# A change to a kernel

A Trainium2 kernel in raw Bass. Each change is traced through the code before it is run; then its result is given, and at the end why.

## The inputs

The reference program's inputs, by name, type and shape:

~~~text
L0_attn_a_x: float32 [32, 256, 128]
L0_attn_a_mu_x: float32 [128]
L0_attn_a_W_x1: float32 [128, 160]
L0_attn_a_W_x2: float32 [128, 5, 32]
L0_attn_a_x_bias: float32 [5, 128]
L0_attn_a_W_r: float32 [128, 64]
L0_attn_a_W_w1: float32 [128, 64]
L0_attn_a_W_w2: float32 [64, 64]
L0_attn_a_b_w2: float32 [64]
L0_attn_a_W_k: float32 [128, 64]
L0_attn_a_W_v: float32 [128, 128]
L0_attn_a_W_g: float32 [128, 128]
L0_attn_a_u: float32 [16, 4]
L0_attn_a_gn_w: float32 [128]
L0_attn_a_gn_b: float32 [128]
L0_attn_a_W_o: float32 [128, 128]
L0_attn_b_wq: float32 [128, 128]
L0_attn_b_bq: float32 [128]
L0_attn_b_wk: float32 [128, 128]
L0_attn_b_bk: float32 [128]
L0_attn_b_wv: float32 [128, 128]
L0_attn_b_bv: float32 [128]
L0_attn_b_wg: float32 [128, 128]
L0_attn_b_bg: float32 [128]
L0_attn_b_wo: float32 [128, 128]
L0_attn_b_bo: float32 [128]
L0_attn_b_wd: float32 [16, 128]
L0_attn_b_bd: float32 [16]
L0_attn_b_gamma: float32 [128]
L0_attn_b_beta: float32 [128]
L0_ffn_router_w: float32 [8, 128]
L0_ffn_w1: float32 [8, 128, 512]
L0_ffn_b1: float32 [8, 512]
L0_ffn_w2: float32 [8, 512, 128]
L0_ffn_b2: float32 [8, 128]
L1_attn_a_A: float32 [128, 128]
L1_attn_a_B_w: float32 [128, 128]
L1_attn_a_C_w: float32 [128, 128]
L1_attn_a_D: float32 [128]
L1_attn_b_Wr: float32 [1024, 128]
L1_attn_b_br: float32 [1024]
L1_attn_b_Wk: float32 [1024, 128]
L1_attn_b_bk: float32 [1024]
L1_attn_b_Wv: float32 [1024, 128]
L1_attn_b_bv: float32 [1024]
L1_attn_b_Wo: float32 [128, 1024]
L1_attn_b_bo: float32 [128]
L1_attn_b_time_decay: float32 [1024]
L1_attn_b_U: float32 [1024]
L1_ffn_w1: float32 [128, 512]
L1_ffn_b1: float32 [512]
L1_ffn_w2: float32 [512, 128]
L1_ffn_b2: float32 [128]
~~~

## The kernel

This version passes the check below. Parts that the changes do not touch are left out, as marked.

~~~python
import concourse.bass as bass
from concourse import mybir
from contextlib import ExitStack
import numpy as np
F32 = mybir.dt.float32
F16 = mybir.dt.float16
BF16 = mybir.dt.bfloat16
U32 = mybir.dt.uint32
ALU = mybir.AluOpType
ACT = mybir.ActivationFunctionType
AX = mybir.AxisListType
P = 128
D = 128
T = 256
B = 32
TOK = B * T
TILES = TOK // P
GT = 4
NG = TILES // GT
GW = GT * P
# ... lines 21 to 26 left out
    k.sb = lambda name, shape, dt=F32: ctx.enter_context(nc.sbuf_tensor(name, shape, dt))
    k.X = k.sb("X", [P, TILES, D])
# ... lines 29 to 42 left out
def layernorm_dve(k, s, dve, g, slot, xn_free, tile=None):
# ... lines 44 to 69 left out
def at_least(eng, sem, v):
    if not (isinstance(v, int) and v <= 0):
        eng.wait_ge(sem, v)
def sems(nc, ctx, stage, names):
    named = {n: ctx.enter_context(nc.semaphore(stage + n)) for n in names.split()}
    def zero():
        with nc.Block() as block:
            @block.gpsimd
            def _(pool):
                runs = []
                for n in sorted(h.num for h in named.values()):
                    if runs and runs[-1].stop == n:
                        runs[-1] = range(runs[-1].start, n + 1)
                    else:
                        runs.append(range(n, n + 1))
                for run in runs:
                    nc.gpsimd.sem_clear(run)
    ctx.callback(zero)
    return named
# ... lines 89 to 94 left out
        block = ctx.enter_context(nc.Block())
        xg = x.rearrange("b (h p) d -> p (b h) d", p=P)
        n = TILES // 4
        half = len(loads) // 2
        @block.sync
        def _(sp):
            nc.sync.dma_start(k.X[:, 0:n, :], xg[:, 0:n, :]).then_inc(s["x"], 16)
            for dst, src in loads[:half]:
                nc.sync.dma_start(dst, src).then_inc(s["w"], 16)
            for q in range(1, 4):
                nc.sync.dma_start(k.X[:, q * n:(q + 1) * n, :], xg[:, q * n:(q + 1) * n, :]).then_inc(x_in, 16)
            sp.wait_ge(s["w"], 16 * len(loads))
            sp.wait_ge(s["x"], 16)
        @block.scalar
        def _(act):
            for dst, src in loads[half:]:
                nc.scalar.dma_start(dst, src).then_inc(s["w"], 16)
        @block.gpsimd
        def _(pool):
            nc.gpsimd.memset(k.neg_half[:], -0.5)
            nc.gpsimd.memset(k.ident[:], 0.0).then_inc(s["zero"], 1)
            pool.wait_ge(s["zero"], 1)
            nc.gpsimd.affine_select(out=k.ident[:], in_=k.ident[:], compare_op=ALU.not_equal, fill=1.0,
                                    base=0, pattern=[[-1, P]], channel_multiplier=1).then_inc(s["ident"], 1)
            pool.wait_ge(s["ident"], 1)
def stage_ffn(nc, k, tag, w1, b1, w2, b2rep, out=None, arrive=None, loads=()):
    HID = w1.shape[1]
    NJ = HID // P
    with ExitStack() as ctx:
        s = sems(nc, ctx, tag, "ln_tick ln_rstd turned xT_ready up_done gelu_done down_done bias_done res_done stored")
        ps = lambda name, shape: ctx.enter_context(nc.psum_tensor(tag + name, shape, F32))
# ... lines 126 to 130 left out
        block = ctx.enter_context(nc.Block())
# ... lines 132 to 135 left out
            def _(sp):
                for a, b in PARTS:
                    sp.wait_ge(s["res_done"], b)
                    nc.sync.dma_start(og[:, a * GT:b * GT, :], k.X[:, a * GT:b * GT, :]).then_inc(s["stored"], 16)
                sp.wait_ge(s["stored"], 16 * len(PARTS))
        if loads:
            @block.sync
            def _(sp):
                begin_loads(nc, arrive, loads)
                sp.wait_ge(arrive, 16 * len(loads))
# ... lines 146 to 156 left out
                nc.vector.tensor_tensor(xg, y[:, slot, :], xg, ALU.add).then_inc(s["res_done"], 1)
# ... lines 158 to 165 left out
        def _(pool):
            layernorm_pool(k, s, pool, 0)
            layernorm_pool(k, s, pool, 1)
            def one(g):
                if g + 2 < NG:
                    layernorm_pool(k, s, pool, g + 2)
                pool.wait_ge(s["ln_tick"], (g + 1) * LN_TICKS)
                xg = k.X[:, bass.ds(g * GT, GT), :]
                nc.gpsimd.tensor_tensor(xg, xg, b2rep[:, None, :].to_broadcast([P, GT, D]), ALU.add).then_inc(s["bias_done"], 1)
            for g in range(0, NG):
                one(g)
# ... lines 177 to 209 left out
        def _(act):
            def evac(g, slot, wait):
                act.wait_ge(s["turned"], g + 1)
                if wait:
                    act.wait_ge(s["up_done"], (g - 1) * NJ)
                nc.scalar.copy(xT[:, slot, :], turn[:, slot, :]).then_inc(s["xT_ready"], 1)
            def gelu(g, slot, wait):
                for j in range(NJ):
                    act.wait_ge(s["up_done"], g * NJ + j + 1)
                    if wait and j == 0:
                        act.wait_ge(s["down_done"], g)
                    nc.scalar.activation(hT[:, j, :], hid[:, j, :], ACT.Gelu, bias=b1[:, j:j + 1]).then_inc(s["gelu_done"], 1)
            evac(0, 0, False)
            for g in range(NG):
                gelu(g, g % 2, g > 0)
                if g + 1 < NG:
                    evac(g + 1, (g + 1) % 2, g > 0)
HA = 16
# ... lines 228 to 230 left out
VQ = VD // 2
def stage_rwkv(nc, k, tag, w, x_in, arrive, loads):
    with ExitStack() as ctx:
# ... lines 234 to 237 left out
        ps = lambda name, shape: ctx.enter_context(nc.psum_tensor(tag + name, shape, F32))
        sb = lambda name, shape, dt=F32: ctx.enter_context(nc.sbuf_tensor(tag + name, shape, dt))
        vp = ps("vp", [P, 2, GW])
# ... lines 241 to 254 left out
        S = sb("S", [P, VQ, 2, T + 1])
# ... lines 256 to 258 left out
        th = sb("th", [P, GW])
# ... lines 260 to 262 left out
        ve = sb("ve", [P, GT * HA])
# ... lines 264 to 284 left out
        at = {name: bank[:, b, :] for name, b in BANK.items()}
# ... lines 286 to 288 left out
        block = ctx.enter_context(nc.Block())
        @block.sync
        def _(sp):
            begin_loads(nc, arrive, loads)
            sp.wait_ge(arrive, 16 * len(loads))
        @block.vector
        def _(dve):
# ... lines 296 to 356 left out
            def gate(p):
                dve.wait_ge(s["th_done"], p + 1)
                at_least(dve, s["z_done"], p - 2)
                nc.vector.scalar_tensor_tensor(out=gg[:, p % 3, :], in0=th[:], scalar=1.0, in1=at["gate"],
                                               op0=ALU.add, op1=ALU.mult).then_inc(s["gg_done"], 1)
# ... lines 362 to 385 left out
                nc.vector.tensor_tensor(z[:], nt[:], gg[:, p % 3, :], ALU.mult).then_inc(s["z_done"], 1)
            def residual(p):
                dve.wait_ge(s["y_done"], p + 1)
                xg = k.X[:, p * GT:(p + 1) * GT, :].rearrange("p a b -> p (a b)")
# ... lines 390 to 468 left out
        def _(pe):
# ... lines 470 to 518 left out
            def decay(p):
                pe.wait_ge(s["tw_out"], p + 1)
                pe.wait_ge(s["dm_done"], 5 * p + 5)
                nc.tensor.matmul(at["w"], lhsT=w["a_ww2"][:], rhs=tw[:], start=True, stop=True).then_inc(s["w_done"], 1)
            def gate(p):
                pe.wait_ge(s["xi_done"], 3 * p + 3)
                nc.tensor.matmul(at["gate"], lhsT=w["a_wg"][:], rhs=xi[:, 4, :], start=True, stop=True).then_inc(s["gate_done"], 1)
# ... lines 526 to 546 left out
            def heads(p):
# ... lines 548 to 555 left out
                for i in range(GT):
                    mm = nc.tensor.matmul(oc[:, i, :], lhsT=cv[:, i * P:(i + 1) * P], rhs=w["a_cent"][:], start=False, stop=True,
                                          skip_group_check=True)
# ... lines 559 to 593 left out
        def _(act):
# ... lines 595 to 624 left out
            def decay(p):
                act.wait_ge(s["w_done"], p + 1)
                at_least(act, s["scan_done"], VD * (p - 1))
                nc.scalar.activation(ew[:], at["w"], ACT.Exp, bias=w["a_bw2"][:, 0:1]).then_inc(s["ew_done"], 1)
                act.wait_ge(s["ew_done"], p + 1)
                nc.scalar.activation(dec[:, p % 2, :], ew[:], ACT.Exp, scale=-1.0).then_inc(s["dec_done"], 1)
            def gate(p):
# ... lines 632 to 639 left out
            def layernorm(p):
# ... lines 641 to 643 left out
                for i in range(GT):
                    mm = nc.scalar.activation(k.xn[:, u, i, :], k.X[:, p * GT + i, :], ACT.Identity, scale=rstd[:, u, i:i + 1],
                                              bias=shift[:, u, i:i + 1])
# ... lines 647 to 677 left out
HB = 16
HG = 4
HD = D // HB
QROWS = 3 * HG * HD
# ... lines 682 to 702 stand in the diff
        ps = lambda name, shape: ctx.enter_context(nc.psum_tensor(tag + name, shape, F32))
        sb = lambda name, shape, dt=F32: ctx.enter_context(nc.sbuf_tensor(tag + name, shape, dt))
# ... lines 705 to 707 left out
        vp = ps("vp", [P, GW])
# ... lines 709 to 711 left out
        hi = sb("hi", [P, NS, 2, GW], F16)
        lo = sb("lo", [P, NS, 2, GW], F16)
# ... lines 714 to 722 stand in the diff
            def turn_pairs(g, slot):
                dve.wait_ge(s["xT_ready"], g + 1)
                nc.vector.tensor_reduce(out=XM[:, bass.ds(g * 2, 2)], in_=two(xT[:, slot, :]), axis=AX.X, op=ALU.add).then_inc(s["sum_done"], 1)
                for j in range(4):
# ... lines 727 to 729 left out
                    nc.vector.scalar_tensor_tensor(out=two(cs[:, j, :]), in0=two(qk[:, j, :]), scalar=w["c_bqk"][:, j:j + 1],
                                                   in1=w["c_tab"][:, j:j + 1, :].to_broadcast([P, 2, T]),
# ... lines 732 to 747 stand in the diff
                at = bass.ds(g * GW, GW)
                pool.wait_ge(s["lo_done"], 2 * g + 2)
# ... lines 750 to 756 stand in the diff
                    nc.gpsimd.tensor_tensor(rot[:, j, :], cs[:, 2 * j, :], cs[:, 2 * j + 1, :], ALU.add).then_inc(s["rot_done"], 1)
                if g > 0:
                    store(g - 1, (g - 1) % NS)
            store(NG - 1, (NG - 1) % NS)
            for q in k_out:
                pool.wait_ge(q, K_OUTS * NG // NS)
        @block.scalar
        def _(act):
# ... lines 765 to 769 left out
            def normalise(g, slot):
                at_least(act, s["turned"], g - 1)
                for i in range(GT):
                    n = g * GT + i
                    mm = nc.scalar.activation(k.xn[:, slot, i, :], k.X[:, n, :], ACT.Identity, scale=k.rstd_all[:, n:n + 1],
                                              bias=k.shift_all[:, n:n + 1])
# ... lines 776 to 790 left out
            nc.scalar.mul(hbg[:], w["c_bg"][:], 0.5).then_inc(s["half"], 1)
            act.wait_ge(s["half"], 1)
# ... lines 793 to 795 left out
            for g in range(NG):
                if g + 1 < NG:
                    evac(g + 1, (g + 1) % 2)
# ... lines 799 to 804 stand in the diff
        def _(pe):
# ... lines 806 to 811 left out
            def project(g, slot):
# ... lines 813 to 816 left out
                        .then_inc(s["qk_done"], 1)
# ... lines 818 to 823 stand in the diff
                m.then_inc(s["v_done"], 1)
# ... lines 825 to 830 left out
        def _(sp):
            def store(g, slot):
# ... lines 833 to 911 stand in the diff
        sb = lambda name, shape, dt=F32: ctx.enter_context(nc.sbuf_tensor(tag + name, shape, dt))
        pa = ps("pa", [P, 2, 2, T])
        pb = ps("pb", [P, 2, 2 * T])
# ... lines 915 to 921 stand in the diff
        Dm = sb("Dm", [P, 2, HB, P])
        Vs = sb("Vs", [P, 2, 2, HB, 32])
        pvs = k.xn[:].rearrange("p s (g i) d -> p (s g) (i d)", i=2)
        rec = sb("rec", [P, HG, HG])
        O = sb("O", [P, 2, HB, HD])
# ... lines 927 to 929 left out
        block = ctx.enter_context(nc.Block())
# ... lines 931 to 935 left out
        def _(sp):
# ... lines 937 to 965 stand in the diff
                    pe.wait_ge(rows_in[u], ROWS_IN * (i + 1))
                at_least(pe, s["max_done"], HB * b + h - 1)
                for qt in range(2):
                    m = nc.tensor.matmul(pa[:, h % 2, qt, :], lhsT=Qm[0:QROWS, u, h, qt * P:(qt + 1) * P], rhs=K[0:QROWS, u, h // HG, :],
                                         start=True, stop=True, skip_group_check=True)
                m.then_inc(s["a_done"], 1)
# ... lines 972 to 977 stand in the diff
            def scores_k(i, u, h):
# ... lines 979 to 981 left out
                at_least(pe, s["exp_done"], HB * b + h - 1)
# ... lines 983 to 985 left out
                m.then_inc(s["b_done"], 1)
# ... lines 987 to 1042 left out
            iteration(NI, 0, tail=True)
            turn_back(B - 1, False)
# ... lines 1045 to 1052 stand in the diff
                dve.wait_ge(s["a_done"], HB * b + h + 1)
                if h == 0:
                    at_least(dve, s["mt_done"], b - 1)
                nc.vector.tensor_reduce(out=M[:, u % 2, 2 * h:2 * h + 2], in_=pa[:, h % 2], axis=AX.X, op=ALU.max).then_inc(s["max_done"], 1)
            def negate(i, u):
                b = i * NB + u
                dve.wait_ge(s["mt_done"], b + 1)
# ... lines 1060 to 1063 left out
                nc.vector.tensor_scalar(MT[:, u % 2, :], misc[0:2 * HB, 0, :], -1.0, None, ALU.mult).then_inc(s["neg_done"], 1)
# ... lines 1065 to 1072 left out
            def statistics(b):
                dve.wait_ge(s["vo_done"], b + 1)
                at_least(dve, s["st"], 2 * b)
                nc.vector.bn_stats(st[:], VO[:, bass.ds(b * 2, 2), :].rearrange("p a q -> p (a q)")).then_inc(s["st"], 1)
                dve.wait_ge(s["st"], 2 * b + 1)
                nc.vector.bn_aggr(mv[:, bass.ds(b, 1), :].rearrange("p o c -> p (o c)"), st[:]).then_inc(s["st"], 1)
            def iteration(i, u, first=False, second=False, last=False, tail=False):
                b = i * NB + u
                for t in range(HB):
                    if not (last or tail):
                        maximum(*nxt(i, u), t)
                    if t == 1 and not tail:
# ... lines 1085 to 1093 stand in the diff
                iteration(0, u, first=(u == 0), second=(u == 1))
            for i in range(1, NI - 1):
# ... lines 1096 to 1098 left out
                iteration(NI - 1, u, last=(u == NB - 1))
            iteration(NI, 0, tail=True)
# ... lines 1101 to 1109 stand in the diff
                if g == 0:
                    at_least(act, s["t_done"], 2 * b)
                nc.scalar.copy(pvs[:, g, :], pv[:, g % 2, 0:T]).then_inc(s["ev_done"], 1)
            def place(b):
                act.wait_ge(s["o_done"], b + 1)
                act.wait_ge(s["vs_done"], b + 1)
                nc.scalar.activation(VO[:, bass.ds(b * 2, 2), :], misc[:, 1:3, :], ACT.Identity, bias=w["c_bv"][:, 0:1]).then_inc(s["vo_done"], 1)
            def iteration(i, u, first=False, last=False):
                b = i * NB + u
                for h in range(HB):
                    act.wait_ge(s["b_done"], HB * b + h + 1)
                    if h % HG == 0:
# ... lines 1122 to 1136 stand in the diff
                for u in range(NB):
                    iteration(i, u)
            for u in range(NB):
                iteration(NI - 1, u, last=(u == NB - 1))
            evac(B - 1, HG - 1)
# ... lines 1142 to 1148 stand in the diff
                    .then_inc(s["vs_done"], 1)
            def iteration(i, u, last=False):
                b = i * NB + u
                for h in range(HB):
# ... lines 1153 to 1155 left out
                    pool.wait_ge(s["exp_done"], HB * b + h + 1)
                    diag = E[:, h % 8, 0:4:3, :]
                    nc.gpsimd.tensor_tensor(diag, diag, Dm[:, u % 2, h:h + 1, :].to_broadcast([P, 2, P]), ALU.mult).then_inc(s["dmul_done"], 1)
# ... lines 1159 to 1165 left out
                iteration(NI - 1, u, last=(u == NB - 1))
# ... lines 1167 to 1173 stand in the diff
        mu = ps("mu", [P, B])
        vr = ps("vr", [P, B])
        y = ps("y", [P, 2, GW])
        dm = sb("dm", [P, B])
        sq = sb("sq", [P, B])
        ve = sb("ve", [P, B])
        rs = sb("rs", [P, B])
        nh = sb("nh", [P, B])
        a = sb("a", [P, B])
        sh = sb("sh", [P, B])
        gate = sb("gate", [P, NS, GW])
        za = sb("za", [P, 2, GW])
        z = sb("z", [P, 2, GW])
        block = ctx.enter_context(nc.Block())
        @block.sync
        def _(sp):
            for g in range(NG):
                at_least(sp, s["z_done"], g - NS + 1)
                nc.sync.dma_start(gate[:, g % NS, :], scr["gate"][:, g * GW:(g + 1) * GW]).then_inc(gin[g % NS], 16)
        @block.tensor
        def _(pe):
            nc.tensor.matmul(mu[:], lhsT=w["c_avg"][:], rhs=mv[:, :, 0], start=True, stop=True).then_inc(s["mm"], 1)
            pe.wait_ge(s["var"], 1)
            nc.tensor.matmul(vr[:], lhsT=w["c_avg"][:], rhs=sq[:], start=True, stop=True).then_inc(s["mm"], 1)
            for g in range(NG):
                pe.wait_ge(s["z_done"], g + 1)
                at_least(pe, s["res_done"], g - 1)
                for i in range(GT):
                    m = nc.tensor.matmul(y[:, g % 2, i * P:(i + 1) * P], lhsT=z[:, g % 2, i * P:(i + 1) * P], rhs=w["c_wo"][:],
                                         start=True, stop=True, skip_group_check=True)
                m.then_inc(s["y_done"], 1)
        @block.vector
        def _(dve):
            dve.wait_ge(s["mm"], 1)
            nc.vector.tensor_tensor(dm[:], mv[:, :, 0], mu[:], ALU.subtract).then_inc(s["dm"], 1)
            dve.wait_ge(s["dm"], 1)
            nc.vector.tensor_tensor(sq[:], dm[:], dm[:], ALU.mult).then_inc(s["sqd"], 1)
            dve.wait_ge(s["sqd"], 1)
            nc.vector.tensor_tensor(sq[:], sq[:], mv[:, :, 1], ALU.add).then_inc(s["var"], 1)
            dve.wait_ge(s["mm"], 2)
            nc.vector.tensor_scalar(ve[:], vr[:], LN_EPS, None, ALU.add).then_inc(s["ve"], 1)
# ... lines 1215 to 1217 left out
            dve.wait_ge(s["ab"], 2)
            nc.vector.tensor_tensor(dm[:], mu[:], a[:], ALU.mult).then_inc(s["ab"], 1)
            dve.wait_ge(s["ab"], 3)
            nc.vector.scalar_tensor_tensor(out=sh[:], in0=sh[:], scalar=0.5, in1=dm[:], op0=ALU.mult, op1=ALU.subtract).then_inc(s["ab"], 1)
            def apply(g):
                dve.wait_ge(s["za_done"], g + 1)
                dve.wait_ge(gin[g % NS], 16 * (g // NS + 1))
                at_least(dve, s["y_done"], g - 1)
# ... lines 1226 to 1231 stand in the diff
            for g in range(1, NG):
# ... lines 1233 to 1235 left out
            dve.wait_ge(s["res_done"], NG)
        @block.gpsimd
        def _(pool):
            nc.gpsimd.memset(nh[:], -0.5).then_inc(s["nh"], 1)
# ... lines 1240 to 1245 stand in the diff
            for g in range(NG):
                at_least(act, s["z_done"], g - 1)
                for b in range(2):
                    at = 2 * g + b
                    mm = nc.scalar.activation(za[:, g % 2, b * T:(b + 1) * T], VO[:, 2 * at:2 * at + 2, :].rearrange("p a q -> p (a q)"),
                                              ACT.Identity, scale=a[:, at:at + 1], bias=sh[:, at:at + 1])
                mm.then_inc(s["za_done"], 1)
# ... lines 1253 to 1256 left out
def stage_wkv(nc, k, tag, w):
# ... lines 1258 to 1263 left out
    NCC = w["b_wk"].shape[1] // GW
    UN = 2 * NCC * 2
    N = NG * UN
    with ExitStack() as ctx:
# ... lines 1268 to 1271 left out
        ps = lambda name, shape: ctx.enter_context(nc.psum_tensor(tag + name, shape, F32))
        sb = lambda name, shape, dt=F32: ctx.enter_context(nc.sbuf_tensor(tag + name, shape, dt))
# ... lines 1274 to 1280 left out
        part = sb("part", [P, 3, 2, T])
# ... lines 1282 to 1289 left out
        at_ = sb("at", [P, 4, GW])
# ... lines 1291 to 1297 left out
        decay = sb("decay", [6, NCC * GW], BF16)
# ... lines 1299 to 1306 left out
        block = ctx.enter_context(nc.Block())
# ... lines 1308 to 1314 left out
        def _(sp):
            sp.wait_ge(s["pre_v"], 6)
            for dst, row in ((ubk[:], 1), (decay[0:3, :], 0), (decay[3:6, :], 2), (brr[:], 3), (bvr[:], 4)):
                nc.sync.dma_start(dst, terms[row:row + 1, :, :]).then_inc(s["pre_dma"], 16)
            sp.wait_ge(s["pre_dma"], 80)
        @block.vector
        def _(dve):
# ... lines 1322 to 1400 left out
            def residual(g):
                dve.wait_ge(s["y_done"], (g + 1) * UN)
                dve.wait_ge(s["bias_done"], g + 1)
                xg = k.X[:, bass.ds(g * GT, GT), :]
                nc.vector.tensor_tensor(xg, y[:], xg, ALU.add).then_inc(s["res_done"], 1)
# ... lines 1406 to 1442 left out
        def _(pool):
# ... lines 1444 to 1461 left out
            def group(g, first):
                for m in range(UN):
# ... lines 1464 to 1466 left out
                    if m == 3:
                        pool.wait_ge(s["ln_tick"], (g + 1) * LN_TICKS)
                        xg = k.X[:, bass.ds(g * GT, GT), :]
# ... lines 1470 to 1478 left out
        def _(pe):
            pe.wait_ge(s["pre_v"], 10)
            pe.wait_ge(s["pre_dma"], 80)
            for wn, cc, delta in FOLDS:
                nc.tensor.matmul(delta, lhsT=mean[:], rhs=w[wn][:, cc * GW:(cc + 1) * GW], start=True, stop=False,
                                 skip_group_check=True)
                nc.tensor.matmul(delta, lhsT=share[:], rhs=ROWS[wn][:, cc * GW:(cc + 1) * GW], start=False, stop=True,
                                 skip_group_check=True).then_inc(s["delta_done"], 1)
# ... lines 1487 to 1498 left out
            def gate(n, m, slot):
# ... lines 1500 to 1578 left out
        def _(act):
# ... lines 1580 to 1595 left out
            def gate(n, m):
# ... lines 1597 to 1613 left out
            def back(n, m):
# ... lines 1615 to 1651 left out
NE = 8
CAP = 2 * T // NE + 1
ROUNDS = -(-CAP // 8)
NJH = 4
QB = 4
NQ = B // QB
SL = NE * CAP
NCH = 5
CH = SL // NCH
QW = QB * CAP
RB = P // NE
def stage_route(nc, k, tag, w, xn_d, val_d, idx_d):
    with ExitStack() as ctx:
        s = sems(nc, ctx, tag, "ln_tick ln_rstd xn_done turned xT_ready logits stored0 stored1 soft exp_done rows work top0 top1 out")
        ps = lambda name, shape: ctx.enter_context(nc.psum_tensor(tag + name, shape, F32))
        sb = lambda name, shape, dt=F32: ctx.enter_context(nc.sbuf_tensor(tag + name, shape, dt))
        turn = ps("turn", [P, 2, GW])
        lg = ps("lg", [P, TILES, NE])
        rows = ps("rows", [P, 2, T])
# ... lines 1671 to 1686 left out
        block = ctx.enter_context(nc.Block())
        @block.sync
        def _(sp):
            for i in range(0, NG // 2):
                for u in range(2):
                    g = i * 2 + u
                    sp.wait_ge(s["xn_done"], (g + 1) * GT)
                    nc.sync.dma_start(xn_d[bass.ds(g * GT, GT), :, :].rearrange("a p d -> p a d"),
                                      k.xn[:, u, :, :]).then_inc(stored[u], 16)
            for u in range(2):
                sp.wait_ge(stored[u], 16 * (NG // 2))
            for r, top in enumerate((s["top0"], s["top1"])):
                sp.wait_ge(top, 3 * ROUNDS)
                nc.sync.dma_start(val_d[r * P:(r + 1) * P, :], val[:, r, 0:CAP]).then_inc(s["out"], 16)
                nc.sync.dma_start(idx_d[r * P:(r + 1) * P, :], idf[:, r, 0:CAP]).then_inc(s["out"], 16)
            sp.wait_ge(s["out"], 64)
# ... lines 1703 to 1774 left out
        def _(pool):
            for i in range(0, NG // 2):
                for u in range(2):
                    g = i * 2 + u
                    pool.wait_ge(s["ln_tick"], (g + 1) * MOMENTS)
                    nc.gpsimd.tensor_tensor(rstd[:, u, :], vareps[:, u, :], k.neg_half[:], ALU.pow).then_inc(s["ln_rstd"], 1)
# ... lines 1781 to 1811 left out
        def _(act):
            def evac(g, slot, wait):
                act.wait_ge(s["turned"], g + 1)
                if wait:
                    act.wait_ge(s["logits"], g - 1)
                nc.scalar.copy(xT[:, slot, :], turn[:, slot, :]).then_inc(s["xT_ready"], 1)
            evac(0, 0, False)
            evac(1, 1, False)
            for i in range(1, NG // 2):
                for u in range(2):
                    evac(i * 2 + u, u, True)
            act.wait_ge(s["soft"], 2)
            nc.scalar.activation(ex[:], dl[:], ACT.Exp).then_inc(s["exp_done"], 1)
def stage_experts(nc, k, tag, w, xn_d, val_d, idx_d, arrive, loads):
    with ExitStack() as ctx:
        s = sems(nc, ctx, tag, "const slots cols_ps cols high low stage0 stage1 onehot misc misc_free up_done gelu_done "
                 "down_done y_done sel_done first_part last_first mid_part last_part ahead root root_done shift_done")
        ps = lambda name, shape: ctx.enter_context(nc.psum_tensor(tag + name, shape, F32))
        sb = lambda name, shape, dt=F32: ctx.enter_context(nc.sbuf_tensor(tag + name, shape, dt))
        misc = ps("misc", [P, 4, 512])
# ... lines 1832 to 1835 left out
        both = sb("both", [B, 2, SL])
        cols = sb("cols", [CH, 2, NCH, B])
# ... lines 1838 to 1842 left out
        xg = sb("xg", [P, 2, NE, QB, CAP])
# ... lines 1844 to 1857 left out
        block = ctx.enter_context(nc.Block())
# ... lines 1859 to 1862 left out
        OUTS = {2: 0, 4: 1, 5: 2, 6: 3}
# ... lines 1864 to 1881 left out
            def load(q, slot):
                if q >= 2:
                    sp.wait_ge(s["misc"], ring["g", q - 2, 7] + 1)
                nc.sync.dma_start(xs[:, slot, :, :], xn_d[bass.ds(q * 2 * QB, 2 * QB), :, :].rearrange("a p d -> p a d"))\
                    .then_inc(stage[slot], 16)
                nc.sync.dma_start(ir[:, slot, :, :].rearrange("p b s -> p (b s)"),
                                  idx_d[bass.ds(q * QB * NE, QB * NE), :].rearrange("r c -> (r c)").partition_broadcast(P))\
                    .then_inc(stage[slot], 16)
# ... lines 1890 to 2041 left out
            nc.vector.tensor_copy(cols[:].rearrange("p i c b -> p (i c b)"), yp[0:CH, 0, 0:2 * NCH * B]).then_inc(s["cols"], 1)
# ... lines 2043 to 2178 left out
    HALF = NG // 2
# ... lines 2180 to 2186 left out
        ps = lambda name, shape: ctx.enter_context(nc.psum_tensor(tag + name, shape, F32))
        sb = lambda name, shape: ctx.enter_context(nc.sbuf_tensor(tag + name, shape, F32))
# ... lines 2189 to 2206 left out
        block = ctx.enter_context(nc.Block())
# ... lines 2208 to 2210 left out
        def _(sp):
            begin_loads(nc, arrive, loads)
            sp.wait_ge(arrive, 16 * len(loads))
# ... lines 2214 to 2226 left out
                nc.vector.tensor_tensor(group(n), y, group(n), ALU.add).then_inc(s["res_done"], 1)
# ... lines 2228 to 2405 left out
    rows = lambda w: c(w.reshape(-1, P, w.shape[-1]).transpose(1, 0, 2))
# ... lines 2407 to 2418 left out
    at = np.arange(P)
    o["b_tri"] = ((at[:, None] < at[None, :]) | (at[None, :] == 0)).astype(np.float32)
    o["b_mask"] = np.stack([at > 0, at >= 0], axis=1).astype(np.float32)
    time = np.stack([at, np.where(at == 0, T - 1, P - 1 + at)])
# ... lines 2423 to 2438 left out
        at = LR * min(i, 3)
# ... lines 2440 to 2458 left out
    rows = cent.reshape(HA, 2, VQ, P).transpose(1, 0, 2, 3)
# ... lines 2460 to 2462 left out
    hh, dd, g = p // (HD * HG), (p // HG) % HD, p % HG
# ... lines 2464 to 2483 left out
    o["c_kaug"] = np.tile(kaug, (1, HG)).astype(np.float16)
# ... lines 2485 to 2504 left out
        scr = retention_scratch(nc)
# ... lines 2506 to 2540 left out
~~~

## The check

Each version is built for the chip and then run in the instruction-level simulator with its race detector on. The run must end, and the outputs must be finite and agree with the reference within bounds. A version can fail by a data race, a semaphore race, a deadlock, NaN or inf, wrong values, a read of memory that it has not written, or a refusal by the build. The simulator fills memory that was never written with NaN and refuses most reads of bytes that still belong to an earlier tile.

## Change 1, to the kernel above

~~~diff
--- before.py
+++ after.py
@@ -682,21 +682,110 @@
 AUG = 5
 KROWS = QROWS + AUG
 NB = 4
+class Decay:
+    BL = B * HB // P
+    HALVES = 2
+    HL = BL // HALVES
+    HBT = B // HALVES
+    HALF = HBT * HB
+    def __init__(self, nc, ctx, tag, w, scr, XM, LD):
+        self.nc, self.w, self.scr, self.XM, self.LD = nc, w, scr, XM, LD
+        self.s = sems(nc, ctx, tag, "pre mm th e ld ldd back full parts r_out")
+        sb = lambda name, shape, dt=F32: ctx.enter_context(nc.sbuf_tensor(tag + name, shape, dt))
+        self.hb = sb("hb", [HB, 1])
+        self.ec = sb("ec", [HB, 1])
+        self.t = sb("t", [HB, B])
+        self.L4 = sb("L4", [P, self.BL])
+        self.full = sb("full", [P, 2, self.HL, P])
+        self.part = sb("part", [P, 4, self.HL, P], F16)
+    def cols(self, half):
+        return slice(half * self.HBT, (half + 1) * self.HBT)
+    def blocks(self, half):
+        return slice(half * self.HL, (half + 1) * self.HL)
+    def constants(self, dve):
+        nc, s = self.nc, self.s
+        nc.vector.memset(self.ec[:], -9 * float(np.log(2.0))).then_inc(s["pre"], 1)
+        nc.vector.tensor_scalar(self.hb[:], self.w["c_bd"][:], 0.5, None, ALU.mult).then_inc(s["pre"], 1)
+    def mean_product(self, pe, half, out):
+        self.nc.tensor.matmul(out, lhsT=self.w["c_wd"][:], rhs=self.XM[:, self.cols(half)], start=True, stop=True, skip_group_check=True)\
+            .then_inc(self.s["mm"], 1)
+    def logs(self, act, half, ps):
+        nc, s = self.nc, self.s
+        t = self.t[:, self.cols(half)]
+        act.wait_ge(s["pre"], 2)
+        act.wait_ge(s["mm"], half + 1)
+        nc.scalar.activation(t, ps, ACT.Tanh, scale=0.5 / T, bias=self.hb[:, 0:1]).then_inc(s["th"], 1)
+        act.wait_ge(s["th"], half + 1)
+        nc.scalar.activation(t, t, ACT.Exp, scale=-4 * float(np.log(2.0)), bias=self.ec[:, 0:1]).then_inc(s["e"], 1)
+        act.wait_ge(s["e"], half + 1)
+        nc.scalar.activation(t, t, ACT.Ln, scale=-1.0, bias=1.0).then_inc(s["ld"], 1)
+    def logs_out(self, sp, half):
+        sp.wait_ge(self.s["ld"], half + 1)
+        self.nc.sync.dma_start(self.scr["ld"][self.cols(half), :].rearrange("b h -> h b"), self.t[:, self.cols(half)],
+                               allow_slow_non_contiguous=True).then_inc(self.s["ldd"], 16)
+    def logs_back(self, sp, half):
+        nc, s = self.nc, self.s
+        sp.wait_ge(s["ldd"], 16 * (half + 1))
+        at = slice(half * self.HALF, (half + 1) * self.HALF)
+        flat = self.scr["ld"].rearrange("b h -> (b h)")[at]
+        nc.sync.dma_start(self.L4[:, self.blocks(half)], flat.rearrange("(l p) -> p l", p=P), allow_slow_non_contiguous=True)\
+            .then_inc(s["back"], 16)
+        nc.sync.dma_start(self.LD[:, at], flat[None, :].to_broadcast([P, self.HALF])).then_inc(s["back"], 16)
+    def parts(self, dve, half):
+        nc, s = self.nc, self.s
+        full, part = self.full, self.part
+        dve.wait_ge(s["back"], 32 * (half + 1))
+        at_least(dve, s["r_out"], 64 * half)
+        rep = self.L4[:, self.blocks(half)][:, :, None].to_broadcast([P, self.HL, P])
+        for r in range(2):
+            nc.vector.tensor_tensor(full[:, r], rep, self.w["c_row"][:, r:r + 1, :].to_broadcast([P, self.HL, P]), ALU.mult)\
+                .then_inc(s["full"], 1)
+        for r in range(2):
+            dve.wait_ge(s["full"], 2 * half + r + 1)
+            nc.vector.tensor_copy(part[:, 2 * r], full[:, r]).then_inc(s["parts"], 1)
+        for r in range(2):
+            dve.wait_ge(s["parts"], 4 * half + r + 1)
+            nc.vector.tensor_tensor(part[:, 2 * r + 1], full[:, r], part[:, 2 * r], ALU.subtract).then_inc(s["parts"], 1)
+    def rows_out(self, sp, half):
+        nc, s = self.nc, self.s
+        sp.wait_ge(s["parts"], 4 * (half + 1))
+        for r in range(4):
+            nc.sync.dma_start(self.scr["aug"][r][self.cols(half)].rearrange("(l b) h q -> (b h) l q", l=self.HL),
+                              self.part[:, r]).then_inc(s["r_out"], 16)
+    def rows_landed(self, eng, half):
+        eng.wait_ge(self.s["r_out"], 64 * (half + 1))
+class Rows:
+    def __init__(self, nc, ctx, tag, w, scr):
+        self.nc, self.w, self.scr = nc, w, scr
+        self.s = sems(nc, ctx, tag, "zeroed const in0 in1 in2 in3")
+        self.came = [self.s[f"in{u}"] for u in range(NB)]
+        self.Qm = ctx.enter_context(nc.sbuf_tensor(tag + "Qm", [KROWS, NB, HB, T], F16))
+        self.K = ctx.enter_context(nc.sbuf_tensor(tag + "K", [KROWS, NB, HG, T], F16))
+    def load(self, sp, b):
+        nc, u, scr = self.nc, b % NB, self.scr
+        at = bass.ds(b * T, T)
+        nc.sync.dma_start(self.K[0:QROWS, u], scr["k"].rearrange("r m g t -> (r m) g t")[:, :, at]).then_inc(self.came[u], 16)
+        for hh in range(HG):
+            rows = slice(3 * HD * hh, 3 * HD * (hh + 1))
+            nc.sync.dma_start(self.Qm[rows, u, hh:HB:HG, :], scr["q"][hh][:, :, at]).then_inc(self.came[u], 16)
+        nc.sync.dma_start(self.Qm[QROWS + 1:KROWS, u, :, 0:P], scr["aug"][:, bass.ds(b, 1)].rearrange("r b h q -> r (b h) q"))\
+            .then_inc(self.came[u], 16)
 def stage_retention(nc, k, tag, w, scr):
     with ExitStack() as ctx:
         VO = ctx.enter_context(nc.sbuf_tensor(tag + "VO", [P, TILES, D], F32))
         XM = ctx.enter_context(nc.sbuf_tensor(tag + "XM", [P, B], F32))
         LD = ctx.enter_context(nc.sbuf_tensor(tag + "LD", [P, B * HB], F32))
-        Qm = ctx.enter_context(nc.sbuf_tensor(tag + "Qm", [KROWS, NB, HB, T], F16))
-        retention_project(nc, k, tag + "p", w, scr, VO, XM)
         mv = ctx.enter_context(nc.sbuf_tensor(tag + "mv", [P, B, 2], F32))
-        retention_decay(nc, k, tag + "d", w, scr, XM, LD, Qm)
-        retention_attend(nc, k, tag + "t", w, scr, VO, LD, Qm, mv)
+        with ExitStack() as inner:
+            decay = Decay(nc, inner, tag + "d", w, scr, XM, LD)
+            rows = Rows(nc, inner, tag + "r", w, scr)
+            retention_project(nc, k, tag + "p", w, scr, VO, XM, decay, rows)
+            retention_attend(nc, k, tag + "t", w, scr, VO, LD, decay, rows, mv)
         retention_finish(nc, k, tag + "f", w, scr, VO, mv)
-def retention_project(nc, k, tag, w, scr, VO, XM):
+def retention_project(nc, k, tag, w, scr, VO, XM, decay, rows):
     with ExitStack() as ctx:
         s = sems(nc, ctx, tag, "xn_done turned xT_ready sum_done qk_done cs_done rot_done hi_done lo_done "
-                 "g_done th_done gate_done v_done v_out half out0 out1 out2 out3")
+                 "g_done th_done gate_done v_done v_out half out0 out1 out2 out3 g_out0 g_out1")
         NS = 4
         out_sem = (s["out0"], s["out1"], s["out2"], s["out3"])
         k_out = scr["k_out"]
@@ -714,9 +803,12 @@
         th = sb("th", [P, GW])
         gateb = sb("gateb", [P, GW])
         hbg = sb("hbg", [P, 1])
-        gate = sb("gate", [P, NS, GW])
+        gate = sb("gate", [P, 2, GW])
+        g_out = (s["g_out0"], s["g_out1"])
         two = lambda ap: ap.rearrange("p (b t) -> p b t", b=2)
-        OUTS, K_OUTS = 16 * 4, 16 * 3
+        OUTS, K_OUTS = 16 * 3, 16 * 3
+        DECAY_AT = NG // 2 + 1
+        CLEARS = 2 * NB
         block = ctx.enter_context(nc.Block())
         @block.vector
         def _(dve):
@@ -732,16 +824,20 @@
                                                    op0=ALU.add, op1=ALU.mult).then_inc(s["cs_done"], 1)
             def work(g, slot, i):
                 dve.wait_ge(s["th_done"], g + 1)
+                at_least(dve, g_out[g % 2], 16 * (g // 2))
+                nc.vector.scalar_tensor_tensor(out=gate[:, g % 2, :], in0=th[:], scalar=1.0, in1=gateb[:], op0=ALU.add,
+                                               op1=ALU.mult).then_inc(s["gate_done"], 1)
                 at_least(dve, out_sem[slot], OUTS * i)
-                nc.vector.scalar_tensor_tensor(out=gate[:, slot, :], in0=th[:], scalar=1.0, in1=gateb[:], op0=ALU.add,
-                                               op1=ALU.mult).then_inc(s["gate_done"], 1)
                 at_least(dve, k_out[slot], K_OUTS * i)
                 for j in range(2):
                     dve.wait_ge(s["hi_done"], 2 * g + j + 1)
                     nc.vector.tensor_tensor(lo[:, slot, j, :], rot[:, j, :], hi[:, slot, j, :], ALU.subtract).then_inc(s["lo_done"], 1)
+            decay.constants(dve)
             for g in range(NG):
                 turn_pairs(g, g % 2)
                 work(g, g % NS, g // NS)
+                if g == DECAY_AT + 3:
+                    decay.parts(dve, 0)
         @block.gpsimd
         def _(pool):
             def store(g, slot):
@@ -750,7 +846,16 @@
                 for term, ks in enumerate((hi, hi, lo)):
                     rows = slice(term * HD, (term + 1) * HD)
                     nc.gpsimd.dma_start(scr["k"][:, rows, :, at].rearrange("r d g t -> r (d g) t"), ks[:, slot, 1, :]).then_inc(k_out[slot], 16)
+            def clear(n):
+                u, half = n // 2, n % 2
+                pool.wait_ge(rows.s["zeroed"], n + 1)
+                nc.gpsimd.memset(rows.Qm[:, u, half * HB // 2:(half + 1) * HB // 2, :], 0.0).then_inc(rows.s["zeroed"], 1)
+            nc.gpsimd.memset(rows.K[96:KROWS], 0.0).then_inc(rows.s["zeroed"], 1)
+            for n in range(3):
+                clear(n)
             for g in range(NG):
+                if 3 <= g < CLEARS:
+                    clear(g)
                 for j in range(2):
                     pool.wait_ge(s["cs_done"], 4 * g + 2 * j + 2)
                     at_least(pool, s["lo_done"], 2 * g - 1 + j)
@@ -799,6 +904,8 @@
                 if g + 2 < NG:
                     normalise(g + 2, g % 2)
                 gates(g)
+                if g == DECAY_AT:
+                    decay.logs(act, 0, vp[0:HB, 0:decay.HBT])
                 values(g)
                 split(g, g % NS, g // NS)
         @block.tensor
@@ -818,6 +925,10 @@
                 at_least(pe, s["th_done"], g)
                 nc.tensor.matmul(gp[:], lhsT=w["c_wg"][:], rhs=xT[:, slot, :], start=True, stop=True).then_inc(s["g_done"], 1)
                 at_least(pe, s["v_out"], g)
+                if g == DECAY_AT:
+                    pe.wait_ge(s["sum_done"], DECAY_AT - 1)
+                    decay.mean_product(pe, 0, vp[0:HB, 0:decay.HBT])
+                    pe.wait_ge(decay.s["th"], 1)
                 for i in range(GT):
                     m = nc.tensor.matmul(vp[:, i * P:(i + 1) * P], lhsT=xT[:, slot, i * P:(i + 1) * P], rhs=w["c_wv"][:],
                                          start=True, stop=True, skip_group_check=True)
@@ -833,79 +944,39 @@
                 at = bass.ds(g * GW, GW)
                 sp.wait_ge(s["gate_done"], g + 1)
                 sp.wait_ge(s["lo_done"], 2 * g + 2)
-                nc.sync.dma_start(scr["gate"][:, at], gate[:, slot, :]).then_inc(out_sem[slot], 16)
+                nc.sync.dma_start(scr["gate"][:, at], gate[:, g % 2, :]).then_inc(g_out[g % 2], 16)
                 for term, qs in enumerate((hi, lo, hi)):
                     rows = slice(term * HD, (term + 1) * HD)
                     nc.sync.dma_start(scr["q"][:, rows, :, at].rearrange("r d g t -> r (d g) t"), qs[:, slot, 0, :]).then_inc(out_sem[slot], 16)
+            sp.wait_ge(rows.s["zeroed"], 1)
+            for u in range(NB):
+                nc.sync.dma_start(rows.K[QROWS:KROWS, u].rearrange("r g t -> r (g t)"), w["c_kaug"]).then_inc(rows.s["const"], 16)
             for g in range(NG):
                 store(g, g % NS)
+                if g == DECAY_AT:
+                    decay.logs_out(sp, 0)
+                if g == DECAY_AT + 1:
+                    decay.logs_back(sp, 0)
+                if g == DECAY_AT + 3:
+                    decay.rows_out(sp, 0)
+            sp.wait_ge(rows.s["const"], 16 * NB)
+            sp.wait_ge(rows.s["zeroed"], 1 + CLEARS)
+            decay.rows_landed(sp, 0)
+            sp.wait_ge(out_sem[0], OUTS)
+            sp.wait_ge(k_out[0], K_OUTS)
+            sp.wait_ge(out_sem[1], OUTS)
+            sp.wait_ge(k_out[1], K_OUTS)
+            for b in range(NB - 1):
+                rows.load(sp, b)
             for q in out_sem:
                 sp.wait_ge(q, OUTS * NG // NS)
-def retention_decay(nc, k, tag, w, scr, XM, LD, Qm):
+            for q in g_out:
+                sp.wait_ge(q, 16 * NG // 2)
+def retention_attend(nc, k, tag, w, scr, VO, LD, decay, rows, mv):
     with ExitStack() as ctx:
-        s = sems(nc, ctx, tag, "pre mm th e ld ldd back parts r_out biased")
-        BL = B * HB // P
-        ps = ctx.enter_context(nc.psum_tensor(tag + "ps", [HB, B], F32))
-        sb = lambda name, shape, dt=F32: ctx.enter_context(nc.sbuf_tensor(tag + name, shape, dt))
-        hb = sb("hb", [HB, 1])
-        ec = sb("ec", [HB, 1])
-        t = sb("t", [HB, B])
-        L4 = sb("L4", [P, BL])
-        full = sb("full", [P, 2, BL, P])
-        part = sb("part", [P, 4, BL, P], F16)
-        LN2 = float(np.log(2.0))
-        block = ctx.enter_context(nc.Block())
-        @block.gpsimd
-        def _(pool):
-            nc.gpsimd.memset(Qm[:], 0.0)
-        @block.tensor
-        def _(pe):
-            nc.tensor.matmul(ps[:], lhsT=w["c_wd"][:], rhs=XM[:], start=True, stop=True).then_inc(s["mm"], 1)
-        @block.scalar
-        def _(act):
-            act.wait_ge(s["pre"], 2)
-            act.wait_ge(s["mm"], 1)
-            nc.scalar.activation(t[:], ps[:], ACT.Tanh, scale=0.5 / T, bias=hb[:, 0:1]).then_inc(s["th"], 1)
-            act.wait_ge(s["th"], 1)
-            nc.scalar.activation(t[:], t[:], ACT.Exp, scale=-4 * LN2, bias=ec[:, 0:1]).then_inc(s["e"], 1)
-            act.wait_ge(s["e"], 1)
-            nc.scalar.preload_act_table_set("natural_log_exp_and_others")
-            nc.scalar.activation(t[:], t[:], ACT.Ln, scale=-1.0, bias=1.0).then_inc(s["ld"], 1)
-        @block.sync
-        def _(sp):
-            sp.wait_ge(s["ld"], 1)
-            nc.sync.dma_start(scr["ld"].rearrange("b h -> h b"), t[:], allow_slow_non_contiguous=True).then_inc(s["ldd"], 16)
-            sp.wait_ge(s["ldd"], 16)
-            flat = scr["ld"].rearrange("b h -> (b h)")
-            nc.sync.dma_start(L4[:], flat.rearrange("(l p) -> p l", p=P), allow_slow_non_contiguous=True).then_inc(s["back"], 16)
-            nc.sync.dma_start(LD[:], flat[None, :].to_broadcast([P, B * HB])).then_inc(s["back"], 16)
-            sp.wait_ge(s["back"], 32)
-            for r in range(4):
-                sp.wait_ge(s["parts"], 6)
-                nc.sync.dma_start(scr["aug"][r].rearrange("(l b) h q -> (b h) l q", l=BL), part[:, r]).then_inc(s["r_out"], 16)
-            sp.wait_ge(s["r_out"], 64)
-        @block.vector
-        def _(dve):
-            nc.vector.memset(ec[:], -9 * LN2).then_inc(s["pre"], 1)
-            nc.vector.tensor_scalar(hb[:], w["c_bd"][:], 0.5, None, ALU.mult).then_inc(s["pre"], 1)
-            for g in range(NG):
-                xg = k.X[:, g * GT:(g + 1) * GT, :]
-                nc.vector.tensor_tensor(xg, xg, w["c_bo"][:, None, :].to_broadcast([P, GT, D]), ALU.add).then_inc(s["biased"], 1)
-            dve.wait_ge(s["back"], 32)
-            rep = L4[:][:, :, None].to_broadcast([P, BL, P])
-            for r in range(2):
-                nc.vector.tensor_tensor(full[:, r], rep, w["c_row"][:, r:r + 1, :].to_broadcast([P, BL, P]), ALU.mult).then_inc(s["parts"], 1)
-            for r in range(2):
-                dve.wait_ge(s["parts"], r + 1)
-                nc.vector.tensor_copy(part[:, 2 * r], full[:, r]).then_inc(s["parts"], 1)
-            for r in range(2):
-                dve.wait_ge(s["parts"], r + 3)
-                nc.vector.tensor_tensor(part[:, 2 * r + 1], full[:, r], part[:, 2 * r], ALU.subtract).then_inc(s["parts"], 1)
-def retention_attend(nc, k, tag, w, scr, VO, LD, Qm, mv):
-    with ExitStack() as ctx:
-        s = sems(nc, ctx, tag, "init const in0 in1 in2 in3 m_in0 m_in1 m_in2 m_in3 a_done max_done mt_done neg_done b_done exp_done "
+        s = sems(nc, ctx, tag, "init m_in0 m_in1 m_in2 m_in3 a_done max_done mt_done neg_done b_done exp_done "
                  "dmul_done pv_done ev_done t_done rec_done on_done o_done vo_done dexp vs_done st")
-        rows_in = [s[f"in{u}"] for u in range(NB)]
+        rows_in, K, Qm = rows.came, rows.K, rows.Qm
         m_in = [s[f"m_in{u}"] for u in range(NB)]
         ROWS_IN = 16 * (HG + 2)
         ps = lambda name, shape: ctx.enter_context(nc.psum_tensor(tag + name, shape, F32))
@@ -915,7 +986,6 @@
         pv = ps("pv", [P, 2, 2 * T])
         tb = ps("tb", [P, HG, HG, 32])
         misc = ps("misc", [P, 4, P])
-        K = sb("K", [KROWS, NB, HG, T], F16)
         M = sb("M", [P, 2, 2 * HB])
         MT = sb("MT", [2 * HB, 2, P], F16)
         E = sb("E", [P, 8, 4, P])
@@ -937,29 +1007,24 @@
             def load_rows(i, u):
                 b = i * NB + u
                 at_least(sp, s["b_done"], HB * (b - NB + 1))
-                at = bass.ds(b * T, T)
-                nc.sync.dma_start(K[0:QROWS, u], scr["k"].rearrange("r m g t -> (r m) g t")[:, :, at]).then_inc(rows_in[u], 16)
-                for hh in range(HG):
-                    rows = slice(3 * HD * hh, 3 * HD * (hh + 1))
-                    nc.sync.dma_start(Qm[rows, u, hh:HB:HG, :], scr["q"][hh][:, :, at]).then_inc(rows_in[u], 16)
-                nc.sync.dma_start(Qm[QROWS + 1:KROWS, u, :, 0:P], scr["aug"][:, bass.ds(b, 1)].rearrange("r b h q -> r (b h) q"))\
-                    .then_inc(rows_in[u], 16)
+                if b == B // 2:
+                    decay.rows_landed(sp, 1)
+                rows.load(sp, b)
             def put_max(i, u):
                 b = i * NB + u
                 sp.wait_ge(s["neg_done"], b + 1)
                 nc.sync.dma_start(Qm[QROWS:QROWS + 1, u].rearrange("o h (a q) -> o (h a) q", a=2), MT[:, u % 2, :]).then_inc(m_in[u], 16)
-            sp.wait_ge(s["init"], 3)
-            for u in range(NB):
-                nc.sync.dma_start(K[QROWS:KROWS, u].rearrange("r g t -> r (g t)"), w["c_kaug"]).then_inc(s["const"], 16)
-            for u in range(NB - 1):
-                load_rows(0, u)
+            decay.logs_out(sp, 1)
+            decay.logs_back(sp, 1)
             for b in range(B):
                 put_max(b // NB, b % NB)
+                if b == 3:
+                    decay.rows_out(sp, 1)
                 if b + NB - 1 < B:
                     load_rows((b + NB - 1) // NB, (b + NB - 1) % NB)
         @block.tensor
         def _(pe):
-            pe.wait_ge(s["const"], 16 * NB)
+            decay.mean_product(pe, 1, misc[0:HB, 3, 0:decay.HBT])
             def scores_q(i, u, h):
                 b = i * NB + u
                 if h == 0:
@@ -972,6 +1037,8 @@
             def turn_max(i, u):
                 b = i * NB + u
                 pe.wait_ge(s["max_done"], HB * (b + 1))
+                if b == 0:
+                    pe.wait_ge(decay.s["th"], 2)
                 at_least(pe, s["neg_done"], b)
                 at_least(pe, s["vo_done"], b - 2)
                 nc.tensor.transpose(misc[0:2 * HB, 0, :], M[:, u % 2, :], k.ident[:]).then_inc(s["mt_done"], 1)
@@ -1045,8 +1112,7 @@
         @block.vector
         def _(dve):
             nc.vector.memset(Vs[:], 0.0).then_inc(s["init"], 1)
-            nc.vector.memset(K[96:KROWS], 0.0).then_inc(s["init"], 1)
-            dve.wait_ge(s["init"], 2)
+            dve.wait_ge(s["init"], 1)
             nc.vector.memset(Vs[:, :, :, :, HD:HD + 1], 1.0).then_inc(s["init"], 1)
             def maximum(i, u, h):
                 b = i * NB + u
@@ -1085,9 +1151,10 @@
                         negate(i, u)
                     if t == 9 and not first and not second:
                         statistics(b - 2)
+                    if t == 10 and b == 2:
+                        decay.parts(dve, 1)
                     if t in (12, 15) and not first:
                         normalise(b - 1, t // 15)
-            dve.wait_ge(s["init"], 3)
             for h in range(HB):
                 maximum(0, 0, h)
             for u in range(NB):
@@ -1101,9 +1168,11 @@
             statistics(B - 1)
         @block.scalar
         def _(act):
-            def decay(b, u, h):
+            def decays(b, u, h):
                 if h == 0:
                     at_least(act, s["dmul_done"], HB * (b - 1))
+                if h == 0 and b == B // 2:
+                    act.wait_ge(decay.s["back"], 64)
                 nc.scalar.activation(Dm[:, u % 2, h, :], w["c_pos"][:], ACT.Exp, scale=LD[:, bass.ds(b * HB + h, 1)]).then_inc(s["dexp"], 1)
             def evac(b, g):
                 act.wait_ge(s["pv_done"], HG * b + g + 1)
@@ -1122,15 +1191,16 @@
                         at_least(act, s["pv_done"], HG * b + h // HG - 1)
                     nc.scalar.activation(E[:, h % 8].rearrange("p a q -> p (a q)"), pb[:, h % 2, :], ACT.Exp).then_inc(s["exp_done"], 1)
                     if not last:
-                        decay(b + 1, u + 1, h)
+                        decays(b + 1, u + 1, h)
                     if h == 3 and not first:
                         evac(b - 1, HG - 1)
                     if h in (7, 11, 15):
                         evac(b, h // HG - 1)
                     if h == 15 and not first:
                         place(b - 1)
+            decay.logs(act, 1, misc[0:HB, 3, 0:decay.HBT])
             for h in range(HB):
-                decay(0, 0, h)
+                decays(0, 0, h)
             for u in range(NB):
                 iteration(0, u, first=(u == 0))
             for i in range(1, NI - 1):
@@ -1142,7 +1212,7 @@
             place(B - 1)
         @block.gpsimd
         def _(pool):
-            pool.wait_ge(s["init"], 3)
+            pool.wait_ge(s["init"], 2)
             def prepare(b, u):
                 at_least(pool, s["pv_done"], HG * (b - 1))
                 nc.gpsimd.tensor_copy(Vs[:, u % 2, :, :, 0:HD], VO[:, bass.ds(b * 2, 2), :].rearrange("p a (h d) -> p a h d", d=HD))\
@@ -1167,7 +1237,7 @@
 def retention_finish(nc, k, tag, w, scr, VO, mv):
     with ExitStack() as ctx:
         NS = 4
-        s = sems(nc, ctx, tag, "mm dm sqd var ve rst ab gin0 gin1 gin2 gin3 za_done z_done y_done res_done nh")
+        s = sems(nc, ctx, tag, "biased mm dm sqd var ve rst ab gin0 gin1 gin2 gin3 za_done z_done y_done res_done nh")
         gin = [s[f"gin{u}"] for u in range(NS)]
         ps = lambda name, shape: ctx.enter_context(nc.psum_tensor(tag + name, shape, F32))
         sb = lambda name, shape, dt=F32: ctx.enter_context(nc.sbuf_tensor(tag + name, shape, dt))
@@ -1226,6 +1296,7 @@
                 nc.vector.tensor_tensor(z[:, g % 2, :], za[:, g % 2, :], gate[:, g % NS, :], ALU.mult).then_inc(s["z_done"], 1)
             def residual(g):
                 dve.wait_ge(s["y_done"], g + 1)
+                dve.wait_ge(s["biased"], g + 1)
                 xg = k.X[:, g * GT:(g + 1) * GT, :].rearrange("p a b -> p (a b)")
                 nc.vector.tensor_tensor(xg, y[:, g % 2, :], xg, ALU.add).then_inc(s["res_done"], 1)
             apply(0)
@@ -1240,6 +1311,9 @@
             pool.wait_ge(s["nh"], 1)
             pool.wait_ge(s["ve"], 1)
             nc.gpsimd.tensor_tensor(rs[:], ve[:], nh[:], ALU.pow).then_inc(s["rst"], 1)
+            for g in range(NG):
+                xg = k.X[:, g * GT:(g + 1) * GT, :]
+                nc.gpsimd.tensor_tensor(xg, xg, w["c_bo"][:, None, :].to_broadcast([P, GT, D]), ALU.add).then_inc(s["biased"], 1)
         @block.scalar
         def _(act):
             act.wait_ge(s["ab"], 4)
~~~

### Trace

1. Hunks in diff order.
- New `Decay` owns semaphores and `hb`, `ec`, `t`, `L4`, `full`, `part`. It works in two halves of 16 batches.
- New `Rows` owns `Qm`, `K`, `zeroed`, `const` and `in0..in3`.
- `stage_retention` opens both around project and attend.
- Project: `gate` drops from 4 slots to 2 with `g_out`; `OUTS` goes from 64 to 48. DVE gains `constants` and `parts`, Pool gains `clear`, ACT gains `logs`, PE gains `mean_product` into `vp`. SP gains the constant rows, the half-0 transfers and three row loads.
- `retention_decay` is removed.
- Attend: `K`, its memset, `const` and the `init` 3 waits go. Half 1 runs through `misc[0:HB, 3, ...]`; `decay` becomes `decays`.
- Finish: the `c_bo` addition to `k.X` moves to Pool under `biased`.

2. Constants: TOK=8192, TILES=64, NG=16, GW=512, NB=4, HB=16, QROWS=96, KROWS=101. `BL`=4, `HL`=2, `HBT`=16, `HALF`=256, `DECAY_AT`=9, `CLEARS`=8. One group covers two batches, so groups 0..7 fill XM columns 0..15. `sum_done >= 8` therefore covers exactly what `self.XM[:, self.cols(0)]` reads. Later DVE writes go to columns 16 and up.

3. Can `vp` be hit while still in use? At g=9 PE passes `at_least(pe, s["v_out"], g)`, so group 8's values have left. It writes `vp[0:16, 0:16]`, then holds at `pe.wait_ge(decay.s["th"], 1)` until the Tanh has read it. ACT reads after `act.wait_ge(s["mm"], half + 1)`, and its logs stand between `gates(9)` and `values(9)`, matching PE's place between the gate and value matmuls. So PE waits for ACT's Tanh, and ACT waits only for an already issued product. The value matmuls use `start=True`, so no older sum survives.

4. The log chain in half 0. `pre` reaches 2 from `constants` before DVE's loop. Tanh, Exp and Ln are separated by waits on `th` and `e`. The removed `preload_act_table_set` carried no data; the Trainium skill's ScalarE page says the back end puts a table load before each activation that needs one. SP issues `logs_out` after store(9) on `ld >= 1`, then `logs_back` after store(10) on `ldd >= 16`. The two DMAs give `back`=32, the full count for both.

5. Could the added SP waits form a circle with DVE? DVE's `parts(0)` follows work(12) and needs `back >= 32`, issued after store(10). SP's `rows_out` follows store(12) and needs `parts >= 4`. Store(12) needs `gate_done` 13 and `lo_done` 26, both before `parts` on DVE. While SP sits at `ld >= 1` after store(9), ACT needs only PE, and PE needs XM sums from group 7. No circle appears.

6. Counts in `parts`: `full` reaches 1 and 2; copies give `parts` 1 and 2; subtracts wait for 1 and 2 and bring it to 4. Half 1 waits for 3 and 4, then 5 and 6, ending at 8. Its overwrite of `full` and `part` follows `r_out >= 64`. Layout: `L4[p, l]` is batch `8l + p//16`, head `p%16`; the store view "(l b) h q -> (b h) l q" with l=2, b=8 gives 128 partitions and the same mapping.

7. Gate slots: DVE at g=2 waits `g_out[0] >= 16`, at g=9 `g_out[1] >= 64`, at g=15 `g_out[1] >= 112`. Each store adds 16, and store(g) issues after the gate is done. Final waits are 16*16//2 = 128, matching eight stores. `out_sem`: three stores make 48, and the end wait is 192, four groups. `lo` keeps its wait on `OUTS * i`. The waits guarding `hi`, `th` and `gateb` stand in left out lines.

8. Clearing: the Pool memset of `K[96:KROWS]` brings `zeroed` to 1; clear(0..2) to 4; clear(3..7) at g=3..7 to 9. `half * HB // 2` gives 0:8 and 8:16, so each slot is complete. SP's constant DMAs into `K` follow `zeroed >= 1`, and the row loads follow `zeroed >= 1 + CLEARS` and `const >= 64`. All of `Qm` has thus been written before use. Memsets on Pool touch SBUF only, and partition 96 is a legal start.

9. Do the early loads of batches 0..2 read DRAM before it is stored? They use groups 0 and 1. SP waits `out_sem[0]`, `k_out[0]`, `out_sem[1]`, `k_out[1]` for one group each. Can group 4 help fill the 48? Its store waits `lo_done >= 10`, and that `lo` write waits `out_sem[0] >= 48` and `k_out[0] >= 48`; no borrowing is possible on SP's stores, and Pool's printed `pool.wait_ge(s["lo_done"], 2 * g + 2)` does the same for keys. `rows_landed(sp, 0)` covers `aug`. `came[u]` gets one key, four query and one aug DMA, 96 = `ROWS_IN`.

10. Names: both `store` functions assign `rows`, but inside their own scope; `clear` and the SP body use the parameter. In attend the helper became `decays`, so `decay.logs` reaches the object.

11. Removed waits in attend: PE's `const` and SP's zeroing are replaced by project's SP waits, before that block ends. `init` now reaches 2: Vs zero, `dve.wait_ge(s["init"], 1)`, the ones; Pool waits 2. DVE's maximum no longer depends on K's memset, as PE gates on `rows_in`.

12. Half 1: PE writes `misc[0:16, 3, 0:16]` first (`mm`=2), ACT runs Tanh first. PE's first printed `misc` write, `turn_max` for b=0, waits `th >= 2`, so no bank collision there. SP sends the logs before `put_max(0)`, giving `back`=64. DVE runs `parts(1)` at b=2, t=10. SP needs `parts >= 8` after `put_max(3)`, which itself needs negate(3), later on DVE than `parts(1)`. SP then issues `rows_out(1)` and only loads batch 16 after b=13, on `r_out >= 128`.

13. LD columns 256..511 are first read for batch 16; `act.wait_ge(decay.s["back"], 64)` stands at h=0. Columns 0..255 landed before DVE's `back >= 32` in project. A stage boundary separates that from ACT's first `decays(0, 0, h)`.

14. Finish: Pool adds `c_bo` to groups in order, `biased` 1..16. `residual(g)` waits `biased >= g + 1` besides `y_done`. The scaling reads VO, not `k.X`. Broadcast addition in SBUF is legal on Pool.

15. Space: in project `K` adds 8192 B, `Decay` about 4.3 KiB, and `gate` gives back 4096 B. The total over all weights cannot be formed from the printed lines.

16. Weighing: no missing count, cycle or unguarded read was found. The riskiest access is the mean product placed in `vp`, closed by `pe.wait_ge(decay.s["th"], 1)`; next is the early row load, closed by the `out_sem`/`k_out` waits. Residual risk is space and left out lines. The forecast is a pass.

Verdict before the run: it passes the check (chance of passing: 80 in 100).

### Result

The version passed the check. It also gave the right result on a Trainium2 chip.

## Why change 1 passed

A near version failed with a data race:

~~~text
RaceCondition: Serialization hazard (Pool instruction with Q7 core 0 writing SBUF partitions 96-111 then Pool instruction with Q7 core 6 writing SBUF partitions 96-111): the earlier instruction is Pool instruction #279 and engine Pool is only synchronized with Pool instructions through #278 when the current instruction issues; two Q7 cores both reading, or both writing, the same 16 SBUF partitions at the same time can corrupt data and hang the Pool engine (seen on trn2 hardware). Make the Pool engine wait for the earlier instruction's completion before it issues the current one.
Earlier instruction:
[cut]
~~~

From that version to this one:

~~~diff
--- before.py
+++ after.py
@@ -849,4 +849,5 @@
             def clear(n):
                 u, half = n // 2, n % 2
+                pool.wait_ge(rows.s["zeroed"], n + 1)
                 nc.gpsimd.memset(rows.Qm[:, u, half * HB // 2:(half + 1) * HB // 2, :], 0.0).then_inc(rows.s["zeroed"], 1)
             nc.gpsimd.memset(rows.K[96:KROWS], 0.0).then_inc(rows.s["zeroed"], 1)
~~~

The tightest place is the first two Pool memsets in `retention_project`. `rows.K[96:KROWS]` starts at partition 96, so Q7 core 0 writes partitions 96 to 100. `clear(0)` then writes `rows.Qm[:, 0, 0:8, :]` from partition 0, where core 6 handles 96 to 111. The bytes differ, but two cores write in one 16-partition block.

The Trainium skill's GPSIMD page says consecutive Pool instructions are no barrier between cores: a core starts the next once its own share is done. That two cores writing the same 16 partitions can corrupt data or hang Pool comes from the message.

`pool.wait_ge(rows.s["zeroed"], n + 1)` closes it. For n=0 it waits for `zeroed` 1, the completion increment of the K memset. Later clears all start at partition 0, so a core meets only its own partitions.

The near version lacked only that wait. Its message reports core 0, then core 6, writing 96-111, with Pool synchronized only through #278 and not #279. No code line is named, but no other printed Pool write starts at 96, and the one added line, which for n=0 waits for the K memset, removes the fault: #279 is the K memset and the later one `clear(0)`.

Before the change K was cleared by `nc.vector.memset` and only Qm by Pool, so the pair did not exist.

The trace in hindsight. The forecast was right, but the deciding risk was never tested: step 8 counts `zeroed` and accepts "partition 96 is a legal start" without asking which cores write there, and step 16 names `vp` as riskiest.

False steps. Step 3, "ACT waits only for an already issued product": `logs` also waits `pre` 2 from DVE, as step 4 notes. Step 5, "ACT needs only PE", omits the same wait; DVE issues `constants` before its loop, so no circle follows. Step 15, "about 4.3 KiB": `Decay` is 2048+2048+128+16+4+4 = 4248 B, about 4.15 KiB.

Step 12's order of negate(3) after `parts(1)` is printed: `negate(i, u)` stands under `if t == 1 and not tail:`, so batch 3's comes after `parts(1)` at b=2, t=10. Step 7's guards and step 15's total are unprinted. The pass settles the space doubt and the simulated orderings.

To carry over. When a change puts Pool instructions with different start partitions next to each other, map each one's Q7 cores from its own start and check that a completion wait separates any two that put different cores on the same 16 partitions, even in different tensors.
